# A change to a kernel

A Trainium2 kernel in raw Bass. Each change is traced through the code before it is run; then its result is given, and at the end why.

## The inputs

The reference program's inputs, by name, type and shape:

~~~text
L0_attn_a_x: float32 [4, 512, 128]
L0_attn_a_W: float32 [400, 128]
L0_attn_b_Wi: float32 [128, 128]
L0_attn_b_Wf: float32 [128, 128]
L0_attn_b_Wg: float32 [128, 128]
L0_attn_b_conv_i: float32 [128, 4]
L0_attn_b_conv_f: float32 [128, 4]
L0_attn_b_g_norm_weight: float32 [128]
L0_attn_b_Wo: float32 [128, 128]
L0_ffn_gate_w: float32 [8, 128]
L0_ffn_expert_bias: float32 [8]
L0_ffn_w1: float32 [8, 128, 352]
L0_ffn_w2: float32 [8, 352, 128]
L0_ffn_w3: float32 [8, 128, 352]
~~~

## The kernel

This version passes the check below. Parts that the changes do not touch are left out, as marked.

~~~python
from contextlib import ExitStack
import concourse.bass as bass
from concourse import mybir
F32 = mybir.dt.float32
BF16 = mybir.dt.bfloat16
I32 = mybir.dt.int32
U32 = mybir.dt.uint32
ALU = mybir.AluOpType
ACT = mybir.ActivationFunctionType
AX = mybir.AxisListType
ADD, SUB, MUL = ALU.add, ALU.subtract, ALU.mult
P = 128
B, T, C = 4, 512, 128
NT = B * T // P
TB = T // P
H, HS = 16, 8
VW = HS + 1
GH = 4
NG = H // GH
GROUPS = B * NG
NE, HID = 8, 352
# ... lines 22 to 27 left out
ROWS, OUTS = 12, 8
# ... lines 29 to 50 left out
def build(nc, x, W, Wi, Wf, Wg, conv_i, conv_f, gnw, Wo, gate_w, ebias, w1, w2, w3, out):
# ... lines 52 to 54 left out
    parts_d = nc.dram_tensor("parts", [2, 2, H, 5, HS, T], BF16, kind="Internal").ap()
    gates_d = nc.dram_tensor("gates", [B, 2, 3, H, T], BF16, kind="Internal").ap()
    yr_d = [nc.dram_tensor(f"token_out{m}", [(HT * TOPK + JOBS) * P, C], F32, kind="Internal").ap() for m in range(4)]
    with ExitStack() as ctx:
        def sb(name, shape, dt=F32):
            return ctx.enter_context(nc.sbuf_tensor(name, shape, dt))
        def sem(name):
            return ctx.enter_context(nc.semaphore(name))
        ps = ctx.enter_context(nc.psum_tensor("ps", [P, 8, 512], F32))
        ident = sb("ident", [P, P])
# ... lines 65 to 81 left out
        WT = sb("WT", [P, 3 * C + H])
        gwT = sb("gwT", [P, NE])
        xt = sb("xt", [P, NT, C])
        xh = sb("xh", [P, NT, C])
        xT = sb("xT", [P, NT * P])
        xs = xT[:, :].rearrange("p (i k c) -> p i k c", i=HT, k=TOPK)
# ... lines 88 to 90 left out
        lnr = sb("lnr", [P, NT])
        mneg = sb("mneg", [P, NT])
        shift = sb("shift", [P, NT])
        s_const = sem("s_const")
        s_x = [sem(f"s_x{b}") for b in range(B)]
# ... lines 96 to 98 left out
        s_act = sem("s_act")
        s_pool = sem("s_pool")
        s_var = sem("s_var")
# ... lines 102 to 107 stand in the diff
        count = {"dve": 0, "act": 0, "pool": 0}
        own = {"dve": (nc.vector, s_dve), "act": (nc.scalar, s_act), "pool": (nc.gpsimd, s_pool)}
        def link(ins, who="dve"):
            count[who] += 1
            engine, done = own[who]
            ins.then_inc(done, 1)
            engine.wait_ge(done, count[who])
# ... lines 115 to 117 left out
        def norm_number(n, b):
            return b if n == 0 else B + NORMS.index((n, b))
        def norm_turn(n, b):
            return norm_number(n, b) + 1
        def batch(b):
# ... lines 123 to 128 stand in the diff
        def norm_sums(n, b):
            v = nc.vector
            if n == 0:
# ... lines 132 to 138 left out
            for i in range(TB * b, TB * b + TB):
                ins = v.bn_stats(st6[:, i, :], xt[:, i, :])
            link(ins)
        def norm_moments(n, b):
            v = nc.vector
# ... lines 144 to 150 stand in the diff
            g = nc.gpsimd
            g.wait_ge(s_var, norm_turn(n, b))
            ins = g.tensor_tensor(lnr[:, batch(b)], lnv[:, batch(b)], mhalf[:, 0:TB], ALU.pow)
            if by_scalar(n, b):
                link(ins, who="pool")
                ins = g.tensor_tensor(shift[:, batch(b)], mneg[:, batch(b)], lnr[:, batch(b)], MUL)
            ins.then_inc(s_std, 1)
        def norm_apply(n, b):
            v = nc.vector
            if n:
                v.wait_ge(s_xTp, norm_number(n - 1, b) + 1)
# ... lines 162 to 167 stand in the diff
            a.wait_ge(s_std, norm_turn(1, b))
            for i in range(TB * b + 2 * k, TB * b + 2 * k + 2):
                a.activation(xh[:, i, :], xt[:, i, :], ACT.Identity, bias=shift[:, i:i + 1], scale=lnr[:, i:i + 1]).then_inc(s_nact, 1)
        def turn_tensor(n, b, bank):
# ... lines 172 to 179 stand in the diff
        def turn_scalar(n, b, bank):
            a = nc.scalar
            a.wait_ge(s_xTp, norm_number(n, b) + 1)
            stored = {1: hf_of(b), 2: 1 + hf_of(b), 3: 1 + hf_of(b)}.get(n, 0)
            if stored:
                a.wait_ge(s_xs, 32 * stored)
            a.activation(xT[:, 512 * b:512 * b + 512], ps[:, bank, :], ACT.Copy).then_inc(s_xT, 1)
        def hf_of(b):
            return b // 2
        L8 = sb("L8", [P, HT, NE])
        V8 = sb("V8", [P, HT, NE])
        Q8 = sb("Q8", [P, HT, NE])
        oh = sb("oh", [P, TOPK, HT, NE])
# ... lines 193 to 220 left out
        qk = room[:, 0:2 * B * T].rearrange("p (n b t) -> p n b t", n=2, b=B)
        gk = room[0:3 * H, 2 * B * T:3 * B * T].bitcast(BF16).rearrange("r (b n t) -> r b n t", b=B, n=2)
        w13 = room[:, 0:NE * 2 * HID].rearrange("p (e m h) -> p e m h", e=NE, m=2)
        room2 = sb("room2", [P, 2 * 3 * T])
        part = room2[:, :].bitcast(BF16).rearrange("p (a n k t) -> p a n k t", a=2, n=2, k=3)
        rest = sb("rest", [P, 2, T])
        inlane = rest[:, :, :].rearrange("p n t -> p (n t)").bitcast(BF16).rearrange("p (r l) -> p r l", r=TOPK * HT)
        tiled = sb("tiled", [P, ROWS * C])
        rows = tiled[:, :].rearrange("p (n c) -> p n c", n=ROWS)
# ... lines 230 to 235 left out
        def key_rows_pool(odd):
            g = nc.gpsimd
            if not odd:
                g.wait_ge(s_std, B)
                link(g.memset(tiled[0:96, 4 * C:12 * C], 0.0), who="pool")
                g.memset(tiled[96:99, 4 * C:12 * C].bitcast(BF16), 1.0).then_inc(s_ones, 1)
# ... lines 242 to 244 left out
            g.wait_ge(s_vzp, B)
# ... lines 246 to 264 left out
        fs = asb("fs", [P, B])
# ... lines 266 to 282 left out
        G3 = turned3[:, 0:9 * TB * H // 2].bitcast(BF16).rearrange("p (b i k h) -> p b i k h", b=3, i=TB, k=3)
        tmp = asb("tmp", [P, 3, GH, VW])
        YS = asb("YS", [P, TB, H, VW])
        rn = asb("rn", [P, TB, H])
        s_wT = sem("s_wT")
        s_wTc = sem("s_wTc")
        s_qkp = sem("s_qkp")
        s_qk = sem("s_qk")
        s_vzp = sem("s_vzp")
        s_vz = sem("s_vz")
        s_l = sem("s_l")
        s_lg = sem("s_lg")
        s_gp = sem("s_gp")
        s_gt = sem("s_gt")
# ... lines 297 to 303 stand in the diff
        s_most = sem("s_most")
# ... lines 305 to 310 stand in the diff
        s_gstore = sem("s_gstore")
        s_early = sem("s_early")
        s_ones = sem("s_ones")
        s_z = sem("s_z")
        s_stack = [sem("s_stack0"), sem("s_stack1")]
        s_fill = sem("s_fill")
# ... lines 317 to 329 left out
        BK_S, BK_D, BK_OFF, BK_DIA, BK_T = 0, 4, 5, 6, 7
# ... lines 331 to 338 left out
            return slice(TB * GATE_UNITS[u][0], TB * (GATE_UNITS[u][-1] + 1))
        def unit_of(b):
            return 0 if b == 0 else 1
# ... lines 342 to 352 stand in the diff
            sp.dma_start(ebt[:, :], ebias.partition_broadcast(P)).then_inc(s_eb, 16)
        def fill_sync():
            sp = nc.sync
            sp.wait_ge(s_const, 4)
            for t in (QS, KS):
                rows96 = t[72:96].rearrange("p s h t -> p (s h t)").bitcast(F32).rearrange("p (n c) -> p n c", c=C)
                sp.dma_start(rows96, bc(zeros[0:24, :].unsqueeze(1), [24, rows96.shape[1], C])).then_inc(s_fill, 16)
            wide = KS[96:102].rearrange("p s h t -> p (s h t)").bitcast(F32).rearrange("p (n c) -> p n c", c=C)
            sp.dma_start(wide, bc(zeros[0:6, :].unsqueeze(1), [6, wide.shape[1], C])).then_inc(s_fill, 16)
            gates = QS[96:102].rearrange("p s h (n c) -> p (s h n) c", c=P)
            sp.dma_start(gates, bc(onesb[0:6, :].unsqueeze(1), [6, gates.shape[1], P])).then_inc(s_fill, 16)
        def keys_sync(G):
# ... lines 365 to 367 left out
            else:
                sp.wait_ge(s_D, GH * (G - 1))
            if G % 2 == 0:
                heads = slice(GH * (G % NG), GH * (G % NG) + GH)
                to = tiled[99:102, 4 * C:12 * C].bitcast(BF16).rearrange("k (r t) -> k r t", r=GH)
                sp.dma_start(to, gates_d[b, 1, :, heads, :]).then_inc(s_keys[0], 16)
                return
            for r in range(GH):
                sp.dma_start(gate_keys(G, r, slice(99, 102)), gates_d[b, 1, :, GH * (G % NG) + r, :]).then_inc(s_keys[1], 16)
# ... lines 377 to 380 left out
        def gates_store_sync(b):
            sp = nc.sync
# ... lines 383 to 389 stand in the diff
        def rows_of_sync(b, slot, which, first, n, done):
            sp = nc.sync
            src = parts_d[b % 2, which, first:first + n]
            at = first % 8
            for k in range(3):
                to = (QS, KS)[which][24 * k:24 * k + 24, slot, at:at + n, :]
                pieces = src[:, 0:3] if which == 0 else src[:, k:k + 3]
# ... lines 397 to 421 stand in the diff
            keys_sync(0)
            rows_of_sync(0, 0, 1, GH, GH, s_stack[0])
            rows_of_sync(0, 0, 0, GH, GH, s_stack[0])
            keys_sync(1)
# ... lines 426 to 439 stand in the diff
            rows_of_sync(b, slot, 0, 8 * half, 8, s_stack[slot])
            rows_of_sync(b, slot, 1, 8 * half, 8, s_stack[slot])
# ... lines 442 to 448 left out
        def const_pool():
# ... lines 450 to 455 left out
            part1(ident, 0.0)
            triangle(ident, ALU.not_equal, 1.0, 0, [[-1, P]], 1)
            part1(tri, 1.0)
            triangle(tri, ALU.is_ge, 0.0, 0, [[1, P]], -1)
            g.memset(zeros[:, :], 0.0).then_inc(s_const, 1)
            g.memset(onesb[:, :], 1.0).then_inc(s_const, 1)
# ... lines 462 to 474 stand in the diff
            g.iota(iom8[:, :], [[1, NE]], base=-8, channel_multiplier=0, allow_small_or_imprecise_dtypes=True).then_inc(s_const, 1)
            g.iota(iojob[:, :], [[1, JOBS]], base=0, channel_multiplier=0, allow_small_or_imprecise_dtypes=True).then_inc(s_const, 1)
# ... lines 477 to 486 left out
        def bound_turn_tensor(u):
            pe = nc.tensor
            bs = BOUND_UNITS[u]
            n = 2 * len(bs)
# ... lines 491 to 496 stand in the diff
            n = 2 * len(BOUND_UNITS[u])
            pe.wait_ge(s_most, u + 1)
            pe.matmul(ps[:, BK_M, P:P + n], ones[0:n, :], mostd[0:n, u, 0:n], start=True, stop=True).then_inc(s_mxa, 1)
        def unread_tensor(n):
            pe = nc.tensor
            pe.wait_ge(s_const, 1)
            for _ in range(n):
                pe.matmul(ps[:, 6, 3 * P:4 * P], ident[:, :], ident[:, :], start=True, stop=True)
        def weights_tensor():
            pe = nc.tensor
            pe.wait_ge(s_const, 1)
            pe.wait_ge(s_w, 48)
            for n in range(3):
                pe.transpose(ps[:, 7, P * n:P * n + P], Wrows[:, n, :], ident[:, :])
            pe.transpose(ps[:, 7, 3 * P:3 * P + H], Wgr[:, :], ident[0:H, 0:H])
            pe.transpose(ps[:, 7, 3 * P + H:3 * P + H + NE], gwr[:, :], ident[0:NE, 0:NE]).then_inc(s_wT, 1)
        def turn_first_tensor(b):
            if b >= 2:
                nc.tensor.wait_ge(s_xT, b - 1)
            turn_tensor(0, b, b % 2)
        def queries_keys_tensor(b):
            pe = nc.tensor
            pe.wait_ge(s_xT, b + 1)
            if b == 0:
                pe.wait_ge(s_wTc, 2)
# ... lines 522 to 537 stand in the diff
            pe.wait_ge(s_lg, u + 1)
            pe.wait_ge(s_const, 5)
            if u:
                pe.wait_ge(s_gt, 1)
            t, n = unit_tiles(u), TB * H * len(GATE_UNITS[u])
            for o, m in ((0, tri), (n, ones)):
                ins = pe.matmul(ps[:, 6, o:o + n], m[:, :], lg[:, t, :].rearrange("p t h -> p (t h)"), start=True, stop=True)
            ins.then_inc(s_gp, 1)
        def gate_turn_tensor(b):
# ... lines 547 to 549 left out
            pe.wait_ge(s_const, 8)
            if b == 0:
# ... lines 552 to 580 stand in the diff
                ins = a.activation(va[:, i:i + 2, :, 0:HS], src.rearrange("p n (h d) -> p n h d", h=H), ACT.Copy)
            ins.then_inc(s_vz, 1)
        def gates_scalar(u):
# ... lines 584 to 587 left out
            link(a.activation(az[:, t], az[:, t], ACT.Exp, scale=-1.0), who="act")
# ... lines 589 to 595 left out
        def gate_logs_vector(u):
            v = nc.vector
            t = unit_tiles(u)
            v.wait_ge(s_l, u + 1)
            v.scalar_tensor_tensor(lg[:, t], z[:, t], 0.0, az[:, t], ALU.min, SUB).then_inc(s_lg, 1)
        def gate_totals_vector(u):
            v = nc.vector
            bs, nb = unit_batches(u), len(GATE_UNITS[u])
            n = TB * H * nb
            v.wait_ge(s_gp, u + 1)
            own, whole = (ps[:, 6, o:o + n].rearrange("p (b t h) -> p b t h", b=nb, t=TB) for o in (0, n))
            v.tensor_copy(Gt[:, bs, 0, :], own[:, :, 0])
            link(v.tensor_copy(Ct[:, bs, 1, :], whole[:, :, 0]))
            for i in range(2, TB):
                link(v.tensor_tensor(Ct[:, bs, i, :], Ct[:, bs, i - 1, :], whole[:, :, i - 1], ADD))
            v.tensor_tensor(Gt[:, bs, 1:TB, :], Ct[:, bs, 1:TB, :], own[:, :, 1:TB], ADD).then_inc(s_gt, 1)
            v.wait_ge(s_gt, u + 1)
        def gate_parts_vector(u):
            v = nc.vector
            t, bs, nb = unit_tiles(u), unit_batches(u), len(GATE_UNITS[u])
            if u:
                v.wait_ge(s_gTp, 1)
# ... lines 618 to 620 left out
            link(v.tensor_tensor(left, Gt[:, bs], parts[:, :, :, 0, :], SUB))
            link(v.tensor_copy(parts[:, :, :, 1, :], left))
            v.tensor_tensor(parts[:, :, :, 2, :], left, parts[:, :, :, 1, :], SUB).then_inc(s_g3, 1)
        def gate_differences_vector(u):
            v = nc.vector
            bs, nb = unit_batches(u), len(GATE_UNITS[u])
            n = 0
            for i in range(1, TB):
# ... lines 629 to 640 stand in the diff
            v.wait_ge(s_qk, 2 * b + at + 1)
            v.tensor_reduce(mx[:, b, n:n + 1], qk[:, n, b, :], AX.X, ALU.max, apply_absolute_value=True).then_inc(s_mx, 1)
        def bound_most_vector(u):
# ... lines 644 to 647 left out
            v.tensor_scalar(mostd[0:n, u, 0:n], ident[0:n, 0:n], most[0:n, u:u + 1], None, MUL).then_inc(s_most, 1)
        def bound_scale_vector(u):
# ... lines 650 to 653 left out
            own, both = fs[:, first:last], mxa[:, first:last, :]
            link(v.tensor_scalar(both.rearrange("p b n -> p (b n)"), ps[:, BK_M, P:P + n], 1e-8, None, MUL))
            link(v.tensor_tensor(own, both[:, :, 0], both[:, :, 1], MUL))
            link(v.tensor_scalar(own, own, 1e-20, 1e30, ALU.max, ALU.min))
# ... lines 658 to 667 stand in the diff
                    v.wait_ge(s_part, done + step)
                if step == 0 and n == 1:
                    ins = v.tensor_copy(pt[:, 1, 0, :], qk[:, 1, b, :])
                elif step == 0:
                    ins = v.tensor_scalar(pt[:, 0, 0, :], qk[:, 0, b, :], scale, None, MUL)
                elif step == 1 and n == 1:
                    ins = v.tensor_tensor(rest[:, 1, :], qk[:, 1, b, :], pt[:, 1, 0, :], SUB)
                elif step == 1:
                    ins = v.scalar_tensor_tensor(rest[:, 0, :], qk[:, 0, b, :], scale, pt[:, 0, 0, :], MUL, SUB)
                elif step == 2:
                    ins = v.tensor_copy(pt[:, n, 1, :], rest[:, n, :])
                else:
                    ins = v.tensor_tensor(pt[:, n, 2, :], rest[:, n, :], pt[:, n, 1, :], SUB)
                ins.then_inc(s_part, 1)
# ... lines 682 to 688 stand in the diff
                if n == 0:
                    ins = v.scalar_tensor_tensor(rest[:, 0, :], qk[:, 0, b, :], fs[:, b:b + 1], pt[:, 0, 0, :], MUL, SUB)
                else:
                    ins = v.tensor_tensor(rest[:, 1, :], qk[:, 1, b, :], pt[:, 1, 0, :], SUB)
                ins.then_inc(s_part, 1)
            else:
                v.wait_ge(s_part, done + 6)
                v.tensor_tensor(pt[:, n, 2, :], rest[:, n, :], pt[:, n, 1, :], SUB).then_inc(s_part, 1)
        def parts_scalar(b, step):
# ... lines 698 to 708 stand in the diff
            else:
                a.activation(part[:, b % 2, 1, 0, :], qk[:, 1, b, :], ACT.Copy).then_inc(s_part, 1)
        def decayed_pool(b, n):
# ... lines 712 to 718 left out
            g.tensor_tensor(vp[:, b % 2, n, :, :], va[:, TB * b + j, :, :],
                            bc(dec[:, b, n, :].unsqueeze(2), [P, H, VW]), MUL).then_inc(s_vp, 1)
# ... lines 721 to 726 left out
        FRONT = {'totals': 1, 'parts': 2, 'rows': {3: 1, 4: 2, 5: 3}, 'differences': 6, 'clear': {1: 5, 3: 6},
# ... lines 728 to 738 left out
        for U in range(PAIRS * GROUPS):
# ... lines 740 to 748 left out
        def bank_t_released(what):
# ... lines 750 to 752 left out
            elif kind == "turn":
                pe.wait_ge(s_xT, norm_number(*what[1:]) + 1)
# ... lines 755 to 762 left out
        def scores_tensor(G, p):
# ... lines 764 to 768 left out
            if p == 0 and G == 0:
                pe.wait_ge(s_early, 16 * 7)
            elif p == 0 and (half == 0 or G == 1):
                pe.wait_ge(s_stack[slot], stacked(n))
            if p == 0:
                if G < 2:
                    pe.wait_ge(s_ones, G + 1)
                pe.wait_ge(s_keys[G % 2], 16 * (GH if G % 2 else 1) * (G // 2 + 1))
            if U >= 2:
                pe.wait_ge(s_A, U - 1)
            for u in (2 * p, 2 * p + 1):
                kind, r = PLAN[u]
                bank = ps[:, BK_S + 2 * (U % 2) + u % 2, :]
# ... lines 782 to 795 left out
            for r in heads_of(p):
                hh = GH * G + r
                if hh == 0:
                    pe.wait_ge(s_vz, B)
                turn = bank_t_turns.index(("head", hh)) if diff_banks[hh] == BK_T else -1
                if turn == 0:
                    pe.wait_ge(s_fs, len(BOUND_UNITS))
# ... lines 803 to 828 left out
        def diagonal_sums_tensor(G):
            pe = nc.tensor
            b, g = divmod(G, NG)
            pe.wait_ge(s_PD, GH * (G + 1))
# ... lines 833 to 838 left out
        def turn_sums_tensor(G):
            pe = nc.tensor
            pe.wait_ge(s_O, G + 1)
            for k in range(7):
                bank, at = (BK_OFF, P * k) if k < 3 else (BK_DIA, P * (k - 3))
                ins = pe.transpose(ps[:, bank, at:at + P], OT[:, k, :], ident[:, :])
            ins.then_inc(s_OT, 1)
        def heads_tensor():
            pe = nc.tensor
            pe.wait_ge(s_fill, 64)
# ... lines 849 to 858 left out
                    gate_turn_tensor(FRONT['rows'][U])
# ... lines 860 to 866 left out
        def heads_vector():
            v = nc.vector
            for U in range(LAST):
                if U < PAIRS * GROUPS:
# ... lines 871 to 873 left out
                    bank = BK_S + 2 * (U % 2)
                    v.tensor_scalar(A[:, U % 3, :].bitcast(I32), ps[:, bank:bank + 2, :].rearrange("p k t -> p (k t)").bitcast(I32),
# ... lines 876 to 878 left out
                if U == FRONT['totals'] - 1:
                    gate_logs_vector(1)
                if U == FRONT['totals']:
# ... lines 882 to 889 stand in the diff
                    for n in range(2):
                        bound_vector(FRONT['bounds'][U], n)
                if U == FRONT['most']:
                    bound_most_vector(2)
                if U == FRONT['scale']:
                    bound_scale_vector(2)
                if U in FRONT['clear']:
                    if U == 1:
                        v.wait_ge(s_vz, B)
                    v.memset(ps[:, FRONT['clear'][U], :], 0.0).then_inc(s_zb, 1)
                if 0 < b < B - 1 and k in PARTS_VECTOR:
                    parts_vector(b + 1, PARTS_VECTOR[k])
                if 0 < b < B and k in AT_NORMAL:
# ... lines 903 to 907 left out
        def combine_vector(G):
# ... lines 909 to 913 left out
            v.tensor_tensor(tmp[:], far[:, 0:3], bc(rowf[:, b, 1:TB, hs].unsqueeze(3), [P, 3, GH, VW]), MUL).then_inc(s_Y, 1)
            link(v.tensor_copy(YS[:, 0, hs, :], near[:, 0]))
            v.wait_ge(s_Y, 2 * G + 1)
            v.tensor_tensor(YS[:, 1:TB, hs, :], near[:, 1:4], tmp[:], ADD).then_inc(s_Y, 1)
# ... lines 918 to 921 left out
        def normal_vector(b, n):
# ... lines 923 to 927 left out
            if n == 2:
                xb = xt[:, TB * b:TB * b + TB, :].rearrange("p t (h d) -> p t h d", h=H)
                v.tensor_tensor(xb, xb, YS[:, :, :, 0:HS], ADD).then_inc(s_xa, 1)
                v.wait_ge(s_xa, b + 1)
        def square_scalar(G, p):
# ... lines 933 to 935 left out
            if p == 0 and G % NG == 0:
                a.wait_ge(s_fs, bound_unit(G // NG) + 1)
# ... lines 938 to 948 left out
        def take_sums_scalar(G):
# ... lines 950 to 953 left out
            a.activation(OT[:, :, :].rearrange("p k t -> p (k t)"), ps[:, BK_OFF:BK_DIA + 1, :].rearrange("p k t -> p (k t)")[:, P:1024],
                         ACT.Copy).then_inc(s_O, 1)
        def heads_scalar():
            a = nc.scalar
            for U in range(LAST):
                prepare_heads_scalar(U, True)
                if U < PAIRS * GROUPS:
                    G, p = divmod(U, PAIRS)
                    for r in heads_of(p):
# ... lines 963 to 968 stand in the diff
                    parts_scalar(b + 1, PARTS_SCALAR[k])
                at(U, AT_TAKE, take_sums_scalar)
# ... lines 971 to 973 left out
        def heads_pool():
            g = nc.gpsimd
            for G in range(GROUPS):
                for r in range(GH):
                    u = PLAN.index(("diag", r))
                    hh = GH * G + r
# ... lines 980 to 982 left out
                    g.tensor_tensor(w, w, E[:, hh % 4, :], MUL).then_inc(s_PD, 1)
# ... lines 984 to 1053 left out
        BK_A, BK_B, BK_R, BK_Y, BK_F, BK_I, BK_X = 0, 1, 3, 4, 5, 6, 7
# ... lines 1055 to 1082 left out
        def bank_x_tensor(*which):
            if which in bank_t_turns:
                bank_t_released(bank_t_turns[bank_t_turns.index(which) - 1])
            else:
                bank_t_released(X_USES[X_USES.index(which) - 1])
        def turn_x_tensor(n, b):
            bank_x_tensor("turn", n, b)
# ... lines 1090 to 1097 stand in the diff
                sp.dma_start(w2s[0:hw, :, k, :], w2[:, h0:h0 + hw, :].rearrange("e p c -> p e c")).then_inc(s_ww, 16)
        def prepare_tensor(m, stage):
            pe = nc.tensor
            n, hf = 1 + 2 * (m // 2), m % 2
            if stage == "logits":
                pe.wait_ge(s_xT, norm_number(n, 2 * hf + 1) + 1)
                bank_x_tensor("logits", m)
                for i in range(HT):
                    ii = HT * hf + i
                    ins = pe.matmul(ps[:, BK_X, NE * i:NE * i + NE], xT[:, P * ii:P * ii + P], gwT[:, :], start=True, stop=True)
# ... lines 1108 to 1123 left out
        def prepare_scalar(m, stage):
# ... lines 1125 to 1128 left out
            if stage == "high":
                a.wait_ge(s_eq, m + 1)
                a.activation(injobid[:, :, 0, :], injob[:], ACT.Copy, scale=idhi[:, 0:1]).then_inc(s_in, 1)
# ... lines 1132 to 1139 left out
        def prepare_vector(m, stage):
# ... lines 1141 to 1148 left out
            if stage == "softmax":
# ... lines 1150 to 1155 left out
                v.tensor_tensor(L8[:], lgt, e8(m1[:, :]), SUB).then_inc(s_rd, 1)
# ... lines 1157 to 1162 left out
            for k in range(TOPK):
# ... lines 1164 to 1172 left out
                else:
                    v.tensor_tensor(chosen[:], oh[:, 0], oh[:, 1], ADD).then_inc(s_M, 1)
            if stage == "weigh":
                link(v.tensor_tensor(Q16[:], oh[:], both(L8[:]), MUL))
                v.tensor_reduce(wts[:], Q16[:], AX.X, ADD).then_inc(s_wts, 1)
                v.wait_ge(s_wts, m + 1)
            if stage == "slots":
# ... lines 1180 to 1191 left out
                v.tensor_tensor(base[:], rank, cumE[:].rearrange("p e t -> p t e"), ADD).then_inc(s_rk, 1)
# ... lines 1193 to 1200 left out
            if stage == "spread2":
# ... lines 1202 to 1205 left out
                v.tensor_tensor(injobid[:, :, 1, :], injob[:], bc(idlo[:].rearrange("p k t -> p (k t)").unsqueeze(2), wide), MUL).then_inc(s_in, 1)
# ... lines 1207 to 1256 left out
        def prepare_heads_pool(hh):
            if hh in ROOTS_IN_HEADS:
                norm_root(1, ROOTS_IN_HEADS[hh])
# ... lines 1260 to 1267 left out
        def gather_pool(J):
            g = nc.gpsimd
            m, s = divmod(J, JOBS)
            if s == 0:
# ... lines 1272 to 1278 stand in the diff
                                 bass.IndirectOffsetOnAxis(ap=id_in[:, m % 2, s:s + 1], axis=0)).then_inc(s_row[J % ROWS], 16)
        def return_pool(J):
            g = nc.gpsimd
# ... lines 1282 to 1295 left out
        def add_vector(layer, b):
# ... lines 1297 to 1300 left out
            v.tensor_tensor(xt[:, batch(b), :], xt[:, batch(b), :], y[:, :, 0, :], ADD).then_inc(s_xm, 1)
# ... lines 1302 to 1321 left out
        def turn_scalar_step(m, t):
# ... lines 1323 to 1330 left out
            a.activation(turned[:, n % 2, c0:c1, :].rearrange("p c l -> p (c l)"), ps[:, BK_R, P * c0:P * c1], ACT.Copy).then_inc(s_t, 1)
# ... lines 1332 to 1363 left out
        def job_tensor(J):
            pe = nc.tensor
            m, s = divmod(J, JOBS)
            if J == 0:
                pe.wait_ge(s_ww, 16 * 5)
                pe.wait_ge(s_A, PAIRS * GROUPS)
                pe.wait_ge(s_E, GROUPS * GH)
# ... lines 1371 to 1416 left out
        def take_out_scalar(J):
# ... lines 1418 to 1421 left out
            a.activation(ysb[:, J % OUTS, :], ps[:, BK_Y, 0:P], ACT.Copy).then_inc(s_y, 1)
# ... lines 1423 to 1471 left out
        def mix_vector(J):
# ... lines 1473 to 1478 left out
            v.tensor_tensor(hid[:, J % 2, 0:HID], silu[:, J % 2, :], ps[:, BK_B + J % 2, 0:HID], MUL).then_inc(s_hid, 1)
        def job_vector(J):
            v = nc.vector
            m, s = divmod(J, JOBS)
            if J == 0:
                v.wait_ge(s_D, GROUPS * GH)
# ... lines 1485 to 1538 left out
        def rec_sync():
            sp = nc.sync
            sp.wait_ge(s_S, PAIRS * GROUPS)
            sp.wait_ge(s_D, GROUPS * GH)
# ... lines 1543 to 1548 left out
        def norm_weight_vector():
            v = nc.vector
            v.wait_ge(s_wh, 16 * 7)
            v.tensor_scalar(gnh[:, :], gn[:, :], -0.5, None, MUL).then_inc(s_gnh, 1)
        def project_tensor(b):
            pe = nc.tensor
            pe.wait_ge(s_xT, norm_number(2, b) + 1)
            if b == 0:
                pe.wait_ge(s_wh, 16 * 7)
            for k, bank in enumerate((BK_F, BK_I)):
# ... lines 1559 to 1562 left out
                pe.matmul(ps[:, bank, :], win[:, k, :], xT[:, T * b:T * b + T], start=True, stop=True).then_inc(s_raw, 1)
            bank_x_tensor("gate", b)
            pe.matmul(ps[:, BK_X, :], win[:, 2, :], xT[:, T * b:T * b + T], start=True, stop=True).then_inc(s_raw, 1)
        def taps_scalar(b):
# ... lines 1567 to 1572 left out
            for k, (bank, to) in enumerate(((BK_F, fg), (BK_I, ui))):
                a.wait_ge(s_raw, 3 * b + k + 1)
                a.activation(to[:, b % 2, :], ps[:, bank, :], ACT.Copy, scale=cw[:, k, CONV_K - 1:CONV_K]).then_inc(s_tap, 1)
            a.wait_ge(s_raw, 3 * b + 3)
            a.activation(sg[:, b % 2, :], ps[:, BK_X, :], ACT.Silu).then_inc(s_sg, 1)
        def conv_vector(b, k):
            v = nc.vector
            bank, to, done = ((BK_F, fg, s_cf), (BK_I, ui, s_ci))[k]
# ... lines 1581 to 1586 left out
            ins.then_inc(done, 1)
        def tanh_scalar(b):
            a = nc.scalar
            a.wait_ge(s_cf, b + 1)
            a.activation(th[:, b % 2, :], fg[:, b % 2, :], ACT.Tanh, scale=0.5).then_inc(s_th, 1)
# ... lines 1592 to 1595 left out
        def gate_vector(b):
            v = nc.vector
            v.wait_ge(s_th, b + 1)
            v.tensor_scalar(fg[:, b % 2, :], th[:, b % 2, :], 0.5, 0.5, MUL, ADD).then_inc(s_fg, 1)
        def recur_vector(b):
# ... lines 1601 to 1603 left out
            v.scalar_tensor_tensor(ui[:, b % 2, :], th[:, b % 2, :], 1.0, si[:, b % 2, :], SUB, MUL).then_inc(s_u, 1)
# ... lines 1605 to 1607 left out
            v.tensor_tensor_scan(rec[:, b % 2, :], fg[:, b % 2, :], ui[:, b % 2, :], 0.0, MUL, ADD).then_inc(s_rec, 1)
# ... lines 1609 to 1614 left out
            v.scalar_tensor_tensor(og[:, b % 2, :], rec[:, b % 2, :], gnh[:, 0:1], sg[:, b % 2, :], MUL, MUL).then_inc(s_og, 1)
        def squares_scalar(b):
# ... lines 1617 to 1620 left out
            a.activation(osq[:, b % 2, :], rec[:, b % 2, :], ACT.Square, scale=0.5).then_inc(s_sq, 1)
# ... lines 1622 to 1635 left out
        def means_vector(b):
            v = nc.vector
            v.wait_ge(s_ho, b + 1)
            v.tensor_scalar(msq[:, b, :], ps[:, BK_X, 0:TB], 1.0 / C, LN_EPS, MUL, ADD).then_inc(s_ms, 1)
# ... lines 1640 to 1643 left out
        def output_vector(b):
            v = nc.vector
            v.wait_ge(s_rt, b + 1)
            for t in range(TB):
                i = TB * b + t
                v.scalar_tensor_tensor(xt[:, i, :], ps[:, out_bank(b), P * t:P * t + P], rms[:, b, t:t + 1], xt[:, i, :], MUL, ADD).then_inc(s_xr, 1)
# ... lines 1650 to 1679 left out
        def _(sp):
# ... lines 1681 to 1696 left out
            for b in range(B):
                back_sync(1, b)
                if b % 2:
                    for b2 in (b - 1, b):
                        sp.wait_ge(s_xm, B + b2 + 1)
                        sp.dma_start(out_rows[:, batch(b2), :], xt[:, batch(b2), :]).then_inc(s_out, 16)
            sp.wait_ge(s_out, 16 * B)
        @block.gpsimd
        def _(g):
            const_pool()
            heads_pool()
            for J in range(GROUPS * GH - FIRST_FETCH, ROWS):
                gather_pool(J)
# ... lines 1710 to 1724 stand in the diff
            values_scalar(3)
            gates_scalar(1)
            heads_scalar()
            for J in range(len(TAIL), ALL):
# ... lines 1729 to 1755 stand in the diff
            values_tensor(3)
            heads_tensor()
# ... lines 1758 to 1760 left out
        def _(v):
            norm_stats(0, 0)
# ... lines 1763 to 1784 stand in the diff
            first_parts_vector(1, 1)
            bound_scale_vector(1)
            first_parts_vector(1, 0)
# ... lines 1788 to 1810 left out
~~~

## The check

Each version is built for the chip and then run in the instruction-level simulator with its race detector on. The run must end, and the outputs must be finite and agree with the reference within bounds. A version can fail by a data race, a semaphore race, a deadlock, NaN or inf, wrong values, a read of memory that it has not written, or a refusal by the build. The simulator fills memory that was never written with NaN and refuses most reads of bytes that still belong to an earlier tile.

## Change 1, to the kernel above

~~~diff
--- before.py
+++ after.py
@@ -102,6 +102,7 @@
         s_std = sem("s_std")
         s_norm = sem("s_norm")
         s_nact = sem("s_nact")
+        s_npool = sem("s_npool")
         s_xTp = sem("s_xTp")
         s_xT = sem("s_xT")
         s_out = sem("s_out")
@@ -123,6 +124,8 @@
             return slice(TB * b, TB * b + TB)
         def by_scalar(n, b):
             return n == 1 and b < 3
+        def by_pool(n, b):
+            return n == 0 and b > 0
         def norm_stats(n, b):
             norm_sums(n, b)
             norm_moments(n, b)
@@ -144,7 +147,7 @@
             for i in range(TB * b, TB * b + TB):
                 ins = v.bn_aggr(mv[:, i, :], st6[:, i, :])
             link(ins)
-            if by_scalar(n, b):
+            if by_scalar(n, b) or by_pool(n, b):
                 link(v.tensor_scalar(mneg[:, batch(b)], mv[:, batch(b), 0], -1.0, None, MUL))
             v.tensor_scalar(lnv[:, batch(b)], mv[:, batch(b), 1], LN_EPS, None, ADD).then_inc(s_var, 1)
         def norm_root(n, b):
@@ -162,6 +165,11 @@
             v.wait_ge(s_std, norm_turn(n, b))
             for i in range(TB * b, TB * b + TB):
                 v.tensor_scalar(xh[:, i, :], xt[:, i, :], mv[:, i, 0:1], lnr[:, i:i + 1], SUB, MUL).then_inc(s_norm, 1)
+        def norm_pool(b):
+            g = nc.gpsimd
+            g.wait_ge(s_std, norm_turn(0, b))
+            for i in range(TB * b, TB * b + TB):
+                g.tensor_scalar(xh[:, i, :], xt[:, i, :], mneg[:, i:i + 1], lnr[:, i:i + 1], ADD, MUL).then_inc(s_npool, 1)
         def norm_scalar(b, k):
             a = nc.scalar
             a.wait_ge(s_xTp, norm_number(0, b) + 1)
@@ -172,8 +180,10 @@
             pe = nc.tensor
             if by_scalar(n, b):
                 pe.wait_ge(s_nact, TB * (b + 1))
+            elif by_pool(n, b):
+                pe.wait_ge(s_npool, TB * b)
             else:
-                pe.wait_ge(s_norm, TB * (norm_number(n, b) + 1 - (0 if n == 0 else 3)))
+                pe.wait_ge(s_norm, TB * (norm_number(n, b) + 1 - (0 if n == 0 else 6)))
             for k in range(TB):
                 ins = pe.transpose(ps[:, bank, P * k:P * k + P], xh[:, TB * b + k, :], ident[:, :])
             ins.then_inc(s_xTp, 1)
@@ -297,7 +307,6 @@
         s_dif = sem("s_dif")
         s_exp = sem("s_exp")
         s_gTp = sem("s_gTp")
-        s_gT = sem("s_gT")
         s_g3 = sem("s_g3")
         s_mx = sem("s_mx")
         s_mxt = sem("s_mxt")
@@ -305,6 +314,9 @@
         s_mxa = sem("s_mxa")
         s_fs = sem("s_fs")
         s_part = sem("s_part")
+        s_kpart = sem("s_kpart")
+        s_kstore = sem("s_kstore")
+        s_zp = sem("s_zp")
         s_gpart = sem("s_gpart")
         s_vp = sem("s_vp")
         s_store = sem("s_store")
@@ -342,11 +354,15 @@
         NCONST = 17
         PARTS = 8
         STORES = 16 * 8
+        def parted(b):
+            return PARTS * (b + 1) - 4
+        def stores(b):
+            return STORES * (b + 1) - 16 * 5
         def proj_sync():
             sp = nc.sync
             for b in range(B):
                 sp.dma_start(xt[:, TB * b:TB * b + TB, :], x_rows[:, TB * b:TB * b + TB, :]).then_inc(s_x[b], 16)
-                if b == 0:
+                if b == 1:
                     sp.dma_start(Wrows[:, :, :], W[0:3 * C, :].rearrange("(n p) c -> p n c", p=P)).then_inc(s_w, 16)
                     sp.dma_start(Wgr[:, :], W[3 * C:3 * C + H, :]).then_inc(s_w, 16)
                     sp.dma_start(gwr[:, :], gate_w).then_inc(s_w, 16)
@@ -383,7 +399,8 @@
             sp.wait_ge(s_gpart, b + 1)
             sp.dma_start(gates_d[b].rearrange("n k h t -> (k h) n t"), gk[:, b]).then_inc(s_gstore, 16)
         def store_piece_sync(b, which, k):
-            nc.sync.dma_start(parts_d[b % 2, which, :, k, :, :], part[:, b % 2, which, k % 3, :]).then_inc(s_store, 16)
+            done = s_kstore if b == 0 and which == 1 else s_store
+            nc.sync.dma_start(parts_d[b % 2, which, :, k, :, :], part[:, b % 2, which, k % 3, :]).then_inc(done, 16)
         def store_sync(b, which):
             for k in range((3, 5)[which]):
                 store_piece_sync(b, which, k)
@@ -397,25 +414,25 @@
                 sp.dma_start(to, pieces.rearrange("h k d t -> (k d) h t")).then_inc(done, 16)
         def first_stack_sync():
             sp = nc.sync
-            sp.wait_ge(s_part, 1)
+            sp.wait_ge(s_kpart, 1)
             store_piece_sync(0, 1, 0)
             store_piece_sync(0, 1, 3)
-            sp.wait_ge(s_part, 3)
+            sp.wait_ge(s_kpart, 3)
             store_piece_sync(0, 1, 1)
             store_piece_sync(0, 1, 4)
+            sp.wait_ge(s_kpart, 4)
+            store_piece_sync(0, 1, 2)
+            sp.wait_ge(s_part, 1)
+            store_piece_sync(0, 0, 0)
+            sp.wait_ge(s_part, 3)
+            store_piece_sync(0, 0, 1)
             sp.wait_ge(s_part, 4)
-            store_piece_sync(0, 1, 2)
-            sp.wait_ge(s_part, 5)
-            store_piece_sync(0, 0, 0)
-            sp.wait_ge(s_fill, 64)
-            sp.wait_ge(s_store, 16 * 6)
-            rows_of_sync(0, 0, 1, 0, GH, s_early)
-            sp.wait_ge(s_part, 7)
-            store_piece_sync(0, 0, 1)
-            sp.wait_ge(s_part, PARTS)
             store_piece_sync(0, 0, 2)
             gates_store_sync(0)
-            sp.wait_ge(s_store, STORES)
+            sp.wait_ge(s_fill, 64)
+            sp.wait_ge(s_kstore, 16 * 5)
+            rows_of_sync(0, 0, 1, 0, GH, s_early)
+            sp.wait_ge(s_store, stores(0))
             rows_of_sync(0, 0, 0, 0, GH, s_early)
             sp.wait_ge(s_gstore, 16)
             sp.dma_start(QS[96:99, 0, 0:8, :], gates_d[0, 0, :, 0:8, :]).then_inc(s_early, 16)
@@ -426,14 +443,14 @@
         def stack_sync(n):
             sp, b, half, slot = nc.sync, n // 2, n % 2, n % 2
             if half == 0:
-                sp.wait_ge(s_part, PARTS * (b + 1))
+                sp.wait_ge(s_part, parted(b))
                 if b >= 2:
                     sp.wait_ge(s_stack[0], stacked(2 * b - 4))
                     sp.wait_ge(s_stack[1], stacked(2 * b - 3))
                 store_sync(b, 0)
                 store_sync(b, 1)
                 gates_sync(b)
-                sp.wait_ge(s_store, STORES * (b + 1))
+                sp.wait_ge(s_store, stores(b))
             if n >= 2:
                 sp.wait_ge(s_S, PAIRS * 2 * (n - 1))
                 sp.wait_ge(s_D, 8 * (n - 1))
@@ -462,13 +479,18 @@
             g.memset(ones[:, :], 1.0).then_inc(s_const, 1)
             g.memset(va[:, :, :, HS:VW], 1.0).then_inc(s_const, 1)
             link(g.memset(mhalf[:, :], -0.5), who="pool")
-            norm_root(0, 0)
             part1(identb, 0.0)
             triangle(identb, ALU.not_equal, 1.0, 0, [[-1, P]], 1)
             part1(negmask, 0.0)
             triangle(negmask, ALU.is_ge, NEG, 0, [[0, TB], [1, P]], -1)
-            for b in range(1, B):
+            norm_root(0, 0)
+            for b in (1, 2):
                 norm_root(0, b)
+                norm_pool(b)
+            key_parts_pool(1)
+            norm_root(0, 3)
+            key_parts_pool(3)
+            norm_pool(3)
             key_rows_pool(False)
             part1(trib, 1.0)
             triangle(trib, ALU.is_ge, 0.0, -1, [[1, P]], -1)
@@ -491,6 +513,8 @@
             pe.wait_ge(s_mx, 2 * (bs[-1] + 1))
             if u == 0:
                 pe.wait_ge(s_wTc, 2)
+            else:
+                pe.wait_ge(s_gpart, (1, B)[u - 1])
             pe.transpose(ps[0:n, BK_M, 0:P], mx[:, bs[0]:bs[-1] + 1, :].rearrange("p b n -> p (b n)"), ident[:, :]).then_inc(s_mxt, 1)
         def bound_spread_tensor(u):
             pe = nc.tensor
@@ -522,16 +546,27 @@
             for at, n in enumerate((1, 0)):
                 if b:
                     pe.wait_ge(s_qk, 2 * b - 1 + at)
+                if b == 1 and n == 1:
+                    pe.wait_ge(s_kpart, 1)
                 pe.matmul(ps[:, 2 + n, :], WT[:, C * n:C * n + C], xT[:, T * b:T * b + T],
                           start=True, stop=True).then_inc(s_qkp, 1)
+        def first_gates_tensor():
+            pe = nc.tensor
+            pe.wait_ge(s_xT, 1)
+            pe.wait_ge(s_wTc, 2)
+            for t in range(TB):
+                at = 256 * (t % 2) + C
+                ins = pe.matmul(ps[:, 4 + t // 2, at:at + H], xT[:, P * t:P * t + P], WT[:, 3 * C:3 * C + H], start=True, stop=True)
+            ins.then_inc(s_zp, 1)
         def values_tensor(b):
             pe = nc.tensor
             if b:
                 pe.wait_ge(s_vz, b)
+            width = C + H if b else C
             for t in range(TB):
                 i = TB * b + t
-                ins = pe.matmul(ps[:, 4 + t // 2, 256 * (t % 2):256 * (t % 2) + C + H], xT[:, P * i:P * i + P],
-                                WT[:, 2 * C:3 * C + H], start=True, stop=True)
+                ins = pe.matmul(ps[:, 4 + t // 2, 256 * (t % 2):256 * (t % 2) + width], xT[:, P * i:P * i + P],
+                                WT[:, 2 * C:2 * C + width], start=True, stop=True)
             ins.then_inc(s_vzp, 1)
         def gate_sums_tensor(u):
             pe = nc.tensor
@@ -552,29 +587,39 @@
                 pe.wait_ge(s_wTc, 2)
                 pe.wait_ge(s_fs, 1)
             else:
-                pe.wait_ge(s_gT, b)
+                pe.wait_ge(s_gpart, b)
                 pe.wait_ge(s_fs, 2)
             k = b - GATE_UNITS[u][0]
             for i in range(TB):
                 ins = pe.matmul(ps[0:3 * H, 7, P * i:P * i + P], G3[:, k, i, :, :].rearrange("p k h -> p (k h)"), identb[:, :],
                                 start=True, stop=True)
             ins.then_inc(s_gTp, 1)
-        def proj_scalar(b):
+        def weights_scalar():
+            a = nc.scalar
+            a.wait_ge(s_wT, 1)
+            a.activation(WT[:, :], ps[:, 7, 0:3 * C + H], ACT.Copy).then_inc(s_wTc, 1)
+            a.activation(gwT[:, :], ps[:, 7, 3 * C + H:3 * C + H + NE], ACT.Copy).then_inc(s_wTc, 1)
+        def take_scalar(b, at):
+            a = nc.scalar
+            n = (1, 0)[at]
+            a.wait_ge(s_qkp, 2 * b + at + 1)
+            a.activation(qk[:, n, b, :], ps[:, 2 + n, :], ACT.Copy).then_inc(s_qk, 1)
+        def gate_in_scalar(b):
             a = nc.scalar
             if b == 0:
-                a.wait_ge(s_wT, 1)
-                a.activation(WT[:, :], ps[:, 7, 0:3 * C + H], ACT.Copy).then_inc(s_wTc, 1)
-                a.activation(gwT[:, :], ps[:, 7, 3 * C + H:3 * C + H + NE], ACT.Copy).then_inc(s_wTc, 1)
-                turn_scalar(0, b, b % 2)
-            for at, n in enumerate((1, 0)):
-                a.wait_ge(s_qkp, 2 * b + at + 1)
-                a.activation(qk[:, n, b, :], ps[:, 2 + n, :], ACT.Copy).then_inc(s_qk, 1)
-            a.wait_ge(s_vzp, b + 1)
+                a.wait_ge(s_zp, 1)
+            else:
+                a.wait_ge(s_vzp, b + 1)
             src = ps[:, 4:6, :].rearrange("p k (n c) -> p (k n) c", n=2)
             a.activation(z[:, batch(b), :], src[:, :, C:C + H], ACT.Copy).then_inc(s_z, 1)
+        def proj_scalar(b):
+            for at in range(2):
+                take_scalar(b, at)
+            gate_in_scalar(b)
         def values_scalar(b):
             a = nc.scalar
             a.wait_ge(s_const, 6)
+            a.wait_ge(s_vzp, b + 1)
             for k in range(2):
                 i = TB * b + 2 * k
                 src = ps[:, 4 + k, :].rearrange("p (n c) -> p n c", n=2)[:, :, 0:C]
@@ -629,12 +674,11 @@
                 v.tensor_tensor(dec[:, bs, n:n + i, :], bc(Ct[:, bs, i:i + 1, :], [P, nb, i, H]), Gt[:, bs, 0:i, :], SUB)
                 n += i
             v.tensor_tensor(rowf[:, bs, 1:TB, :], Gt[:, bs, 1:TB, :], Ct[:, bs, 1:TB, :], SUB).then_inc(s_dif, 1)
-        def gate_rows_vector(b):
-            v = nc.vector
-            v.wait_ge(s_gTp, b + 1)
-            v.tensor_copy(gk[:, b, 0, :], ps[0:3 * H, 7, :]).then_inc(s_gT, 1)
-            v.wait_ge(s_gT, b + 1)
-            v.tensor_scalar(gk[:, b, 1, :], gk[:, b, 0, :], -1.0, None, MUL).then_inc(s_gpart, 1)
+        def gate_rows_scalar(b):
+            a = nc.scalar
+            a.wait_ge(s_gTp, b + 1)
+            a.activation(gk[:, b, 0, :], ps[0:3 * H, 7, :], ACT.Copy)
+            a.activation(gk[:, b, 1, :], ps[0:3 * H, 7, :], ACT.Copy, scale=-1.0).then_inc(s_gpart, 1)
         def bound_vector(b, at):
             v = nc.vector
             n = (1, 0)[at]
@@ -658,10 +702,41 @@
             link(v.reciprocal(own, own))
             link(v.tensor_scalar(own, own, 1.25, 1.0, MUL, ALU.min))
             v.tensor_scalar(feps[:, first:last], own, LOG_EPS, None, MUL).then_inc(s_fs, 1)
+        def key_parts_scalar(step):
+            a = nc.scalar
+            if step == 0:
+                a.activation(part[:, 0, 1, 0, :], ps[:, 3, :], ACT.Copy).then_inc(s_kpart, 1)
+            else:
+                a.wait_ge(s_kpart, 2)
+                a.activation(part[:, 0, 1, 1, :], rest[:, 1, :], ACT.Copy).then_inc(s_kpart, 1)
+        def key_parts_pool(step):
+            g = nc.gpsimd
+            g.wait_ge(s_kpart, step)
+            if step == 1:
+                g.wait_ge(s_qk, 1)
+                g.tensor_tensor(rest[:, 1, :], qk[:, 1, 0, :], part[:, 0, 1, 0, :], SUB).then_inc(s_kpart, 1)
+            else:
+                g.tensor_tensor(part[:, 0, 1, 2, :], rest[:, 1, :], part[:, 0, 1, 1, :], SUB).then_inc(s_kpart, 1)
+        def query_parts_scalar(step):
+            a = nc.scalar
+            if step == 0:
+                a.wait_ge(s_fs, 1)
+                a.wait_ge(s_qk, 2)
+                a.activation(part[:, 0, 0, 0, :], qk[:, 0, 0, :], ACT.Copy, scale=fs[:, 0:1]).then_inc(s_part, 1)
+            else:
+                a.wait_ge(s_part, 2)
+                a.activation(part[:, 0, 0, 1, :], rest[:, 0, :], ACT.Copy).then_inc(s_part, 1)
+        def query_parts_vector(step):
+            v = nc.vector
+            v.wait_ge(s_part, step)
+            if step == 1:
+                v.scalar_tensor_tensor(rest[:, 0, :], qk[:, 0, 0, :], fs[:, 0:1], part[:, 0, 0, 0, :], MUL, SUB).then_inc(s_part, 1)
+            else:
+                v.tensor_tensor(part[:, 0, 0, 2, :], rest[:, 0, :], part[:, 0, 0, 1, :], SUB).then_inc(s_part, 1)
         def first_parts_vector(b, n, steps=range(4)):
             v = nc.vector
             pt = part[:, b]
-            done = PARTS * b + (0 if n else 4)
+            done = parted(b - 1) + (0 if n else 4)
             scale = fs[:, b:b + 1]
             for step in steps:
                 if step:
@@ -682,7 +757,7 @@
         def parts_vector(b, step):
             v = nc.vector
             pt = part[:, b % 2]
-            done = PARTS * b
+            done = parted(b - 1)
             n = (step - 1) % 2
             if step in (3, 4):
                 v.wait_ge(s_part, done + (1, 3)[step - 3])
@@ -698,11 +773,11 @@
             a = nc.scalar
             n, k = (step - 1) % 2, step // 5
             if step == 1:
-                a.wait_ge(s_store, STORES * (b - 1))
+                a.wait_ge(s_store, stores(b - 2))
                 a.wait_ge(s_fs, bound_unit(b) + 1)
                 a.wait_ge(s_qk, 2 * b + 2)
             if k:
-                a.wait_ge(s_part, PARTS * b + 4)
+                a.wait_ge(s_part, parted(b - 1) + 4)
                 a.activation(part[:, b % 2, n, 1, :], rest[:, n, :], ACT.Copy).then_inc(s_part, 1)
             elif n == 0:
                 a.activation(part[:, b % 2, 0, 0, :], qk[:, 0, b, :], ACT.Copy, scale=fs[:, b:b + 1]).then_inc(s_part, 1)
@@ -882,8 +957,6 @@
                     gate_totals_vector(1)
                 if U == FRONT['parts']:
                     gate_parts_vector(1)
-                if U in FRONT['rows']:
-                    gate_rows_vector(FRONT['rows'][U])
                 if U == FRONT['differences']:
                     gate_differences_vector(1)
                 if U in FRONT['bounds']:
@@ -963,6 +1036,8 @@
                         gate_scalar(G, r)
                     square_scalar(G, p)
                 b, k = divmod(U, PAIRS * NG)
+                if U in FRONT['rows']:
+                    gate_rows_scalar(FRONT['rows'][U])
                 if U == FRONT['differences'] + 1:
                     decays_scalar(1)
                 if 0 < b < B - 1 and k in PARTS_SCALAR:
@@ -1090,8 +1165,8 @@
             turn_tensor(n, b, BK_X)
         def weights_sync():
             sp = nc.sync
-            sp.wait_ge(s_part, PARTS * B)
-            sp.wait_ge(s_store, STORES * B)
+            sp.wait_ge(s_part, parted(B - 1))
+            sp.wait_ge(s_store, stores(B - 1))
             sp.dma_start(w13[:, :, 0, 0:HID], w1.rearrange("e c h -> c e h")).then_inc(s_ww, 16)
             sp.dma_start(w13[:, :, 1, 0:HID], w3.rearrange("e c h -> c e h")).then_inc(s_ww, 16)
             for k, (h0, hw) in enumerate(HC):
@@ -1272,7 +1347,7 @@
                 g.wait_ge(s_id, m + 1)
                 g.wait_ge(s_xs, 32 * (m + 1))
             if J == 0:
-                g.wait_ge(s_store, STORES * B)
+                g.wait_ge(s_store, stores(B - 1))
             if J >= ROWS:
                 g.wait_ge(s_tp, turns(J - ROWS))
             g.indirect_dma_start(rows[:, J % ROWS, :], None, xs_d[m],
@@ -1710,15 +1785,27 @@
             jobs_pool()
         @block.scalar
         def _(a):
-            proj_scalar(0)
+            a.preload_act_table_set("natural_log_exp_and_others")
+            weights_scalar()
+            turn_scalar(0, 0, 0)
+            gate_in_scalar(0)
             gates_scalar(0)
+            take_scalar(0, 0)
+            take_scalar(0, 1)
+            key_parts_scalar(0)
+            turn_scalar(0, 1, 1)
+            key_parts_scalar(2)
+            query_parts_scalar(0)
             values_scalar(0)
-            turn_scalar(0, 1, 1)
+            take_scalar(1, 0)
+            query_parts_scalar(2)
+            gate_rows_scalar(0)
+            take_scalar(1, 1)
+            gate_in_scalar(1)
             turn_scalar(0, 2, 0)
-            proj_scalar(1)
             values_scalar(1)
+            proj_scalar(2)
             turn_scalar(0, 3, 1)
-            proj_scalar(2)
             values_scalar(2)
             decays_scalar(0)
             proj_scalar(3)
@@ -1729,27 +1816,26 @@
                 job_scalar(J)
         @block.tensor
         def _(pe):
-            unread_tensor(16)
+            unread_tensor(18)
             weights_tensor()
-            unread_tensor(14)
+            unread_tensor(3)
             turn_first_tensor(0)
             unread_tensor(5)
+            first_gates_tensor()
             queries_keys_tensor(0)
+            turn_first_tensor(1)
+            gate_sums_tensor(0)
+            bound_turn_tensor(0)
+            unread_tensor(5)
+            bound_spread_tensor(0)
             values_tensor(0)
-            turn_first_tensor(1)
-            unread_tensor(6)
-            bound_turn_tensor(0)
-            unread_tensor(6)
-            bound_spread_tensor(0)
-            turn_first_tensor(2)
-            unread_tensor(6)
-            gate_sums_tensor(0)
             queries_keys_tensor(1)
             gate_turn_tensor(0)
             values_tensor(1)
-            turn_first_tensor(3)
+            turn_first_tensor(2)
             queries_keys_tensor(2)
             values_tensor(2)
+            turn_first_tensor(3)
             bound_turn_tensor(1)
             queries_keys_tensor(3)
             bound_spread_tensor(1)
@@ -1763,22 +1849,17 @@
             norm_stats(0, 1)
             norm_apply(0, 0)
             norm_stats(0, 2)
-            norm_apply(0, 1)
             norm_stats(0, 3)
             bound_vector(0, 0)
-            norm_apply(0, 2)
+            gate_logs_vector(0)
             bound_vector(0, 1)
-            norm_apply(0, 3)
             bound_most_vector(0)
-            first_parts_vector(0, 1)
-            gate_logs_vector(0)
+            gate_totals_vector(0)
             bound_scale_vector(0)
-            first_parts_vector(0, 0, range(1))
-            gate_totals_vector(0)
             gate_parts_vector(0)
-            first_parts_vector(0, 0, range(1, 4))
-            gate_rows_vector(0)
+            query_parts_vector(1)
             gate_differences_vector(0)
+            query_parts_vector(3)
             bound_vector(1, 0)
             bound_vector(1, 1)
             bound_most_vector(1)
~~~

### Trace

1. The hunks, in order.
- New `s_npool`. `by_pool` is true for n=0, b>0. `norm_moments` also writes `mneg` for those batches. `norm_pool` writes `xh` on GpSimd.
- `turn_tensor` waits `s_npool`, or `s_norm` with 6 in place of 3.
- `s_gT` goes; `s_kpart`, `s_kstore`, `s_zp` come. `parted` and `stores` rebase the counts.
- Weight loads move to b == 1. Batch 0's key stores count on `s_kstore`, and `first_stack_sync` is reordered.
- Pool order changes: root, pool norms, `key_parts_pool`.
- `bound_turn_tensor` waits `s_gpart`. `queries_keys_tensor(1)` waits `s_kpart`. `first_gates_tensor` writes banks 4 and 5, and `values_tensor(0)` narrows to C columns.
- Gate rows move to ScalarE (bank 7, `gk`). Batch 0's parts are split over ScalarE, GpSimd and VectorE (`part`, `rest`).
- Heads, weights and gather waits are rebased. The front order of ScalarE, TensorE and VectorE is rewritten, including the places of `unread_tensor` (bank 6, columns 384:512).

2. Norm counts. `norm_pool(1)` raises `s_npool` to 4, (2) to 8, (3) to 12; `TB * b` gives 4, 8, 12. VectorE's `s_norm` has 4 from (0,0); three pool and three scalar norms are skipped, hence 6. If the left-out `NORMS` lists n=1 in batch order, (1,3) has number 7 and the wait is 4*(8-6)=8, which matches. `mneg` is written through `link` before `s_var`, and Pool waits `s_var`. `lnr` comes from Pool itself, but `g.wait_ge(s_std, norm_turn(0, b))` is a real wait.

3. Is `(x + mneg) * lnr` the same value? `mneg` is minus the mean, so yes. All operands are in SBUF, legal for GpSimd.

4. Key parts. `s_kpart` goes 1 (ScalarE, from bank 3), 2 (Pool `rest`), 3 (ScalarE), 4 (Pool). Each step waits for the previous value. Pool's read of `qk` waits `s_qk` 1. Bank 3 is rewritten by `queries_keys_tensor(1)` only after `s_kpart` 1 and `s_qk` 1.

5. `rest[:, 1, :]` is reused by `first_parts_vector(1, 1)`. Is Pool's last read ordered before it? `key_parts_pool(3)` precedes `norm_pool(3)`. PE's `turn_first_tensor(3)` waits `s_npool` 12 and precedes `bound_turn_tensor(1)`, whose `s_mxt` feeds `bound_most_vector(1)`, directly before the write (its wait is left out). Each Q7 core works through its instructions in order, so the chain holds.

6. Query parts. `s_part` goes 1 (ScalarE), 2 (VectorE), 3 (ScalarE), 4 (VectorE). `parted(0)=4`, `parted(1)=12`, `parted(3)=28`. `first_parts_vector(1, 1)` starts at 4 and n=0 at 8, ending at 12.

7. Stores. Batch 0: five key pieces make `s_kstore` 80, three query pieces make `s_store` 48, and `stores(0)=128-80=48`. `stores(1)=176=48+128`. Does batch 2's overwrite of `part[:, 0, 1]` need `s_kstore`? SP waits `s_kstore` 80 before issuing the `s_early` rows, scores wait `16 * 7`, and batch 2's parts follow those heads.

8. Banks 4 and 5. `first_gates_tensor` writes columns 128:144 and 384:400. `gate_in_scalar(0)` waits `s_zp`. `values_tensor(0)` has no wait of its own, but it follows `gate_sums_tensor(0)`, which waits `s_lg` 1; that needs `s_l` 1 from `gates_scalar(0)`, after z was taken. `values_tensor(1)` waits `s_vz` 1. Ordered.

9. Bank 7. `gate_turn_tensor(0)` waits `s_fs` 1. `bound_turn_tensor(1)` waits `s_gpart` 1, and unit 2 waits 4. The two ScalarE reads in `gate_rows_scalar` share one increment on the later instruction, and ScalarE is strict FIFO. The value `-ps` equals the negated copy, because a bf16 piece passed through an identity matmul is exact in fp32.

10. Deadlock over the front. ScalarE: `s_wT`, `s_xTp` 1, `s_zp`, `s_qkp` 1 and 2, `s_xTp` 2, `s_kpart` 2, `s_fs` 1, `s_vzp` 1, `s_qkp` 3, `s_part` 2, `s_gTp` 1, `s_qkp` 4, `s_vzp` 2, `s_xTp` 3. PE supplies these in a compatible order: turn 1 needs only Pool; `gate_sums` needs `s_lg`; `bound_turn` needs `s_mx` 2; `values_tensor(0)` follows; `queries_keys_tensor(1)` needs `s_xT` 2. VectorE's `query_parts_vector(3)` waits `s_part` 3, which needs `s_qkp` 3, and PE does not wait on it before that. In the heads, gate rows at U=3, 4, 5 follow that unit's scores. No printed cycle appears.

11. Bank 6. `gate_sums_tensor(0)` writes columns 0:128 (n=4*16=64, twice) and raises `s_gp` to 1. PE's queue then reads:
`gate_sums_tensor(0)`, `bound_turn_tensor(0)`, `unread_tensor(5)`, `bound_spread_tensor(0)`.
`unread_tensor` writes `ps[:, 6, 3 * P:4 * P]` on all 128 partitions with `start=True`; its only wait is `s_const` 1. VectorE meanwhile runs `bound_most_vector(0)` and then `gate_totals_vector(0)`, which waits `s_gp` 1 and reads `ps[:, 6, o:o + n]`, several times over the links.

12. Does anything order these? `s_gp` 1 and `s_mxt` 1 are both raised before the five unread matmuls, so VectorE's waits say nothing of them. PE's next wait on VectorE is `s_most` 1 in `bound_spread_tensor`, after the unread matmuls. Thus PE may write bank 6 while VectorE reads it, and the times are close: VectorE has two or three small instructions after `s_mxt`, while PE runs five fp32 matmuls. Columns differ, but the Trainium skill's PSUM page says that accesses by two engines to one bank and quadrant collide even at disjoint columns. The old order put every `unread_tensor` before `gate_sums_tensor(0)`, so PE's own order placed the fillers before `s_gp`.

13. Does it also spoil values? The `start=True` clears written bits, not data, and both sums are complete. The totals remain correct if only bytes matter; the defect is the unordered same-bank access.

14. Weighing. Counts, buffers and cycles close. The outstanding fault is in step 12: `unread_tensor(5)` writes bank 6 unordered with `gate_totals_vector(0)`'s reads of the same bank. A detector that works by bank should report a PSUM conflict; one that compares bytes only would let it go, and the version would then likely pass. The forecast is a data race through that bank conflict.

Verdict before the run: it fails with a data race (chance of passing: 35 in 100).

### Result

The version failed with a data race.

~~~text
PsumBankConflict: PSUM bank conflict (core 0): DVE READ(ps) and the earlier PE WRITE(ps) both use PSUM bank 6, partitions 0-31, and nothing orders them: the earlier instruction is PE instruction #53 and engine DVE is only synchronized with PE instructions through #48.
Prior Instruction I-3150 :  PE Matmult out=[dt.float32@ps_set+3456:[[4096, 128], [1, 128]]] in=[dt.float32@ident_set:[[128, 128], [1, 128]], dt.float32@ident_set:[[128, 128], [1, 128]]] start_tensor_calc=True stop_tensor_calc=True tile_size=(128, 128) tile_position=(0, 0) 
Current Instruction I-10539 : DVE TensorCopy wait:S[s_gp]>=1 out=[dt.float32@Gt_set:[[256, 128], [1, 16]]] in=[dt.float32@ps_set+3072:[[4096, 128], [1, 16]]] 
~~~

## Trying a fix

Step 12 found it. PE #53 is the last matmul of `unread_tensor(5)`, at 3456 = 6*512 + 384; DVE's copy into `Gt` reads bank 6 at 3072, synchronized only through #48, `bound_turn_tensor(0)`. For this cure the fillers are to precede `s_gp`; moving `gate_sums_tensor(0)` behind them supplies that.

~~~diff
--- before.py
+++ after.py
@@ -1825,7 +1825,7 @@
             queries_keys_tensor(0)
             turn_first_tensor(1)
-            gate_sums_tensor(0)
             bound_turn_tensor(0)
             unread_tensor(5)
+            gate_sums_tensor(0)
             bound_spread_tensor(0)
             values_tensor(0)
~~~

`s_gp` now rises behind every filler in TensorE's queue, so the wait in `gate_totals_vector(0)` covers them. No cycle arises: `s_lg` needs no totals, and `bound_most_vector(0)` precedes the totals on VectorE. `values_tensor(0)` still follows the wait for `s_lg`. The remaining risk is a second fault that this one hid, in the new counts, in the reuse of `rest` or `part`, or in left-out lines. Chance of passing: 80 in 100.

The patched version passed the check.

The run confirms that the patched version has no conflict or race left that the check finds; it was not run on a chip. The patch cures the fault, since the fillers now precede `s_gp` in TensorE's queue. It gives up part of the earlier place of the gate sums: they now follow the `s_mx` wait in `bound_turn_tensor(0)`, but still stand ahead of `bound_spread_tensor(0)`, which they followed before the change. Placing `unread_tensor(5)` ahead of `gate_sums_tensor(0)` would supply the same order.

## Why change 1 failed

The rule, from the Trainium skill's PSUM page: no two of TensorE, ScalarE and VectorE may touch one bank and 32-partition quadrant at once, even at disjoint columns. Before the change, every filler stood ahead of `gate_sums_tensor(0)` in TensorE's queue, so the wait for `s_gp` covered them.

A run on the chip could go wrong too: the page reports an error and wrong read data when such accesses overlap.

The trace in hindsight. The forecast was right. Steps 11 and 12 decided it, naming the bank, the five fillers, the VectorE read and the missing order. Recounted: 4*16 = 64 twice gives columns 0:128; `parted` gives 4, 12 and 28; `stores` gives 48 and 176; 4*(8-6) is 8.

The result settles step 14's doubt whether the detector compares by bank or by bytes: it goes by bank. Step 2 rested on the left-out `NORMS`, step 5 on a left-out wait in `bound_most_vector`, and step 12's "two or three small instructions" was a guess about left-out lines.

The trace named no second fault, and the run of the patched version showed none.

To carry over. When matmuls are moved past a TensorE instruction whose increment releases a VectorE or ScalarE access to PSUM, check that the two use different banks or quadrants, or that another wait orders them; disjoint columns do not separate them.
